# A change to a kernel

A Trainium2 kernel in Tile. Each change is traced through the code before it is run; then its result is given, and at the end why.

## The inputs

The reference program's inputs, by name, type and shape:

~~~text
L0_attn_x: float32 [8, 512, 256]
L0_attn_w_disp: float32 [256, 256]
L0_attn_b_disp: float32 [256]
L0_attn_w_val: float32 [256, 256]
L0_attn_b_val: float32 [256]
L0_attn_rel_pos_emb: float32 [32, 16]
L0_attn_w_state: float32 [16, 16]
L0_attn_b_state: float32 [16]
L0_attn_w_strain: float32 [16, 16]
L0_attn_b_strain: float32 [16]
L0_attn_w_state_i: float32 [16, 16]
L0_attn_w_state_j: float32 [16, 16]
L0_attn_w_pos: float32 [16, 16]
L0_attn_w_bond_out: float32 [16, 1]
L0_attn_b_bond_out: float32 [1]
L0_attn_w_damage: float32 [16, 16]
L0_attn_b_damage: float32 [16]
L0_attn_w_damage_out: float32 [16, 1]
L0_attn_b_damage_out: float32 [1]
L0_attn_w_cproj: float32 [256, 256]
L0_attn_b_cproj: float32 [256]
L0_ffn_gate_w: float32 [256, 64]
L0_ffn_gate_b: float32 [64]
L0_ffn_w1: float32 [64, 256, 1024]
L0_ffn_b1: float32 [64, 1024]
L0_ffn_w2: float32 [64, 1024, 256]
L0_ffn_b2: float32 [64, 256]
L1_attn_Wq: float32 [256, 256]
L1_attn_Wk: float32 [256, 256]
L1_attn_Wv: float32 [256, 256]
L1_attn_Wo: float32 [256, 256]
L1_attn_bo: float32 [256]
L1_attn_rel_emb: float32 [17]
L1_ffn_gate_W: float32 [256, 8]
L1_ffn_W1: float32 [8, 256, 128]
L1_ffn_b1: float32 [8, 128]
L1_ffn_W2: float32 [8, 128, 256]
L1_ffn_b2: float32 [8, 256]
L1_ffn_Ws1: float32 [256, 128]
L1_ffn_bs1: float32 [128]
L1_ffn_Ws2: float32 [128, 256]
L1_ffn_bs2: float32 [256]
L1_ffn_route_scale: float32 []
~~~

## The kernel

This version passes the check below. Parts that the changes do not touch are left out, as marked.

~~~python
from contextlib import ExitStack
import concourse.bass as bass
import concourse.tile as tile
from concourse import mybir
from concourse.masks import make_identity
from concourse._compat import with_exitstack
F32 = mybir.dt.float32
I32 = mybir.dt.int32
U32 = mybir.dt.uint32
AF = mybir.ActivationFunctionType
ALU = mybir.AluOpType
AX = mybir.AxisListType
# ... lines 13 to 15 left out
NB = 8
# ... lines 17 to 20 left out
NTOK = NB * T
# ... lines 22 to 73 left out
def l0_ffn(c, w, tag, between=None):
    nc, tc = c.nc, c.tc
    with ExitStack() as ctx:
# ... lines 77 to 99 left out
        token = numbers("token", NB * NT, -NTOK, P, 1)
# ... lines 101 to 111 left out
        with ExitStack() as rc:
# ... lines 113 to 124 left out
            for b in range(NB):
# ... lines 126 to 184 left out
                before = sp.tile([P, NT, NE0], F32, name="before")
# ... lines 186 to 214 left out
                for i in range(NT):
                    for k in range(TOPK0):
                        nc.tensor.matmul(
                            table, lhsT=sits[:, i * TOPK0 + k, :], rhs=value[:, i, k, :, :],
                            start=(b == 0 and i == 0 and k == 0),
                            stop=(b == NB - 1 and i == NT - 1 and k == TOPK0 - 1),
# ... lines 221 to 229 left out
        with ExitStack() as ec:
# ... lines 231 to 275 left out
            for b in range(NB):
# ... lines 277 to 279 left out
def l0_attn(c, w, tag):
    nc, tc = c.nc, c.tc
    with ExitStack() as ctx:
# ... lines 283 to 390 left out
        before = const.tile([P, P], F32, name="before")
# ... lines 392 to 415 left out
        mv = const.tile([P, NB, NT, 2], F32, name="mv")
        rstd = const.tile([P, NB, NT], F32, name="rstd")
        shift = const.tile([P, NB, NT], F32, name="shift")
# ... lines 419 to 439 left out
        def stats(b):
            for i in range(NT):
                st = sp.tile([P, 6], F32, name="st")
                nc.vector.bn_stats(out=st, in_=c.x[b][:, i, :])
                nc.vector.bn_aggr(out=mv[:, b, i, :], in_=st)
        def deviations(b0, b1):
            nc.scalar.activation(rstd[:, b0:b1], mv[:, b0:b1, :, 1], AF.Sqrt, bias=c.eps)
            nc.vector.reciprocal(out=rstd[:, b0:b1], in_=rstd[:, b0:b1])
            nc.vector.scalar_tensor_tensor(
                out=shift[:, b0:b1], in0=mv[:, b0:b1, :, 0], scalar=-1.0, in1=rstd[:, b0:b1], op0=ALU.mult, op1=ALU.mult
            )
        def norm(b):
            xn = rp.tile([P, NT, D], F32, name="xn")
            for i in range(NT):
                nc.scalar.activation(
                    xn[:, i, :], c.x[b][:, i, :], AF.Identity, bias=shift[:, b, i : i + 1], scale=rstd[:, b, i : i + 1]
                )
            row[b] = {
                "xn": xn, "xnT": rp.tile([P, KC, T], F32, name="xnT"), "zT": rp.tile([P, KC, T], F32, name="zT")
            }
# ... lines 460 to 693 left out
        plan = [
            (-14, norm), (-13, turn, 0), (-12, turn, 1), (-12, add_bias), (-11, means, 0), (-10, means, 1),
# ... lines 696 to 706 left out
        for b in range(NB):
            for k, f, *args in plan:
                slots.setdefault(16 * b + k, []).append((f, b, *args))
        for b in range(2, NB):
            slots.setdefault(b + 2, []).append((stats, b))
        slots.setdefault(NB + 2, []).append((deviations, 2, NB))
        with tc.manual_schedule(engines={nc.tensor.engine, nc.vector.engine, nc.scalar.engine, nc.gpsimd.engine}):
            for b in range(2):
                stats(b)
            deviations(0, 2)
            later = []
            for s in range(min(slots), max(slots) + 2):
                if 0 <= s < 16 * NB:
                    unit_add(s // 16, s % 16)
                if 1 <= s <= 16 * NB:
# ... lines 722 to 725 left out
                if 2 <= s <= 16 * NB + 1:
# ... lines 727 to 742 left out
def l1_ffn_consts(c, w, const):
    nc = c.nc
    k = Ctx()
    def load():
# ... lines 747 to 780 left out
        k.token = numbers("token", NB * NT, 0, P, 1)
# ... lines 782 to 790 left out
def l1_ffn(c, k_, tag, keep, cut_row, spread_first):
# ... lines 792 to 794 left out
    NA = NB * NT
    R = (range(0, cut_row), range(cut_row, NB))
    COUNT = [len(r) * NT for r in R]
    TILES = [2 * n + NE1 - 1 for n in COUNT]
    y_d = [keep["dram"].tile([TILES[h] * P, D], F32, name=f"{tag}_y{h}") for h in range(2)]
    xn_d = [keep["dram"].tile([len(R[h]) * T, D], F32, name=f"{tag}_xn{h}") for h in range(2)]
    def stored(b):
        h = int(b >= cut_row)
        b -= R[h].start
        return xn_d[h][b * T : (b + 1) * T, :].rearrange("(i p) d -> p i d", p=P)
    NROW = len(R[0]) * T
    y2_d = keep["dram"].tile([2 * NROW + P, D], F32, name=f"{tag}_y2")
    slot_i = keep["sbuf"].tile([P, NA, 2], I32, name=f"{tag}_slot")
    half = keep["sbuf"].tile([P, NA, 2], F32, name=f"{tag}_half")
    def fetch(b, i, pool):
        got = pool.tile([P, 2, D], F32, name="got")
        for k in range(2):
            nc.gpsimd.indirect_dma_start(
                out=got[:, k, :], out_offset=None, in_=y_d[b >= cut_row][:, :],
# ... lines 814 to 842 left out
        F.wp, F.xp = pool("we", 4), pool("xe", 6)
        ps4, F.ps, F.ps1 = pool("ps4", 4, space=PSUM), pool("ps", 2, space=PSUM), pool("ps1", 1, space=PSUM)
        F.bank = lambda: ps4.tile([P, T], F32, name="m")
    def stats(b, tiles=range(NT)):
        for i in tiles:
            st = F.sp.tile([P, 6], F32, name="st")
            nc.vector.bn_stats(out=st, in_=c.x[b][:, i, :])
            nc.vector.bn_aggr(out=mv[:, b * NT + i, :], in_=st)
    def deviations(b0, b1_):
        a = slice(b0 * NT, b1_ * NT)
        nc.scalar.activation(rstd[:, a], mv[:, a, 1], AF.Sqrt, bias=c.eps)
        if not F.prompt:
            inverses(b0, b1_)
    def inverses(b0, b1_):
        a = slice(b0 * NT, b1_ * NT)
        nc.vector.reciprocal(out=rstd[:, a], in_=rstd[:, a])
        nc.vector.scalar_tensor_tensor(
            out=shift[:, a], in0=mv[:, a, 0], scalar=-1.0, in1=rstd[:, a], op0=ALU.mult, op1=ALU.mult
        )
    def norm(b, tiles=range(NT), to=None):
        if tiles[0] == 0:
            xn[b] = F.rp.tile([P, NT, D], F32, name="xn") if to is None else to
        for i in tiles:
            n = b * NT + i
            nc.scalar.activation(
                xn[b][:, i, :], c.x[b][:, i, :], AF.Identity, bias=shift[:, n : n + 1], scale=rstd[:, n : n + 1]
            )
        if tiles[-1] == NT - 1:
            nc.sync.dma_start(stored(b), xn[b])
        if not F.prompt:
            nc.gpsimd.tensor_tensor(c.x[b], c.x[b], k_.bs2.unsqueeze(1).to_broadcast([P, NT, D]), ALU.add)
    def bias(b, i):
        nc.gpsimd.tensor_tensor(c.x[b][:, i, :], c.x[b][:, i, :], k_.bs2, ALU.add)
    def turn(b, kc):
        if kc == 0:
            n = b % (len(F.held) + 2)
            xnT[b] = F.held[n] if n < len(F.held) else F.rt.tile([P, KC, T], F32, name="xnT")
        m = F.bank()
        for i in range(NT):
            nc.tensor.transpose(m[:, i * P : (i + 1) * P], xn[b][:, i, kc * P : (kc + 1) * P], c.ident)
        (nc.scalar.copy if kc == 0 or F.prompt else nc.vector.tensor_copy)(xnT[b][:, kc, :], m)
    def gate(b):
        h = int(b >= cut_row)
        m = F.bank()[:, : NT * NE1]
        for i in range(NT):
            for kc in range(KC):
                nc.tensor.matmul(
                    m[:, i * NE1 : (i + 1) * NE1], lhsT=xnT[b][:, kc, i * P : (i + 1) * P],
                    rhs=k_.gate_w[:, kc, :], start=(kc == 0), stop=(kc == KC - 1),
                )
        i0 = (b - R[h].start) * NT
        nc.scalar.copy(lgs[h][:, i0 : i0 + NT, :], m.rearrange("p (i e) -> p i e", e=NE1))
        if not F.hold:
            del xnT[b]
    def share(b):
        if b not in xnT:
            xn[b] = F.rp.tile([P, NT, D], F32, name="xn")
            nc.sync.dma_start(xn[b], stored(b))
            yield
            yield
            for kc in range(KC):
                turn(b, kc)
                yield
        m = F.bank()
        for kc in range(KC):
            nc.tensor.matmul(m, lhsT=k_.ws1[:, kc, :], rhs=xnT[b][:, kc, :], start=(kc == 0), stop=(kc == KC - 1))
        del xnT[b]
        hs = F.hp.tile([P, T], F32, name="hs")
        nc.scalar.activation(hs, m, AF.Gelu, bias=k_.bs1)
        yield
        for i2 in range(2):
            m = F.bank()
            for j in range(2):
                i = 2 * i2 + j
                nc.tensor.matmul(
                    m[:, j * D : (j + 1) * D], lhsT=hs[:, i * P : (i + 1) * P], rhs=k_.ws2, start=True, stop=True
                )
            xs = c.x[b][:, 2 * i2 : 2 * i2 + 2, :]
            nc.vector.scalar_tensor_tensor(
                out=xs, in0=m.rearrange("p (j d) -> p j d", j=2), scalar=0.5, in1=xs, op0=ALU.mult, op1=ALU.add
# ... lines 923 to 934 stand in the diff
                turn(b, 0)
                yield
            if b:
                gate(b - 1)
                yield b - 1
            if b < NB:
# ... lines 941 to 953 stand in the diff
    def shares():
        for b in range(NB - cut_row, NB):
            yield from share(b)
    def choose(h):
        t, lg, n_, n0, tiles = part_of[h], lgs[h], COUNT[h], R[h].start * NT, TILES[h]
        wide = [P, n_, NE1]
        a = slice(n0, n0 + n_)
        def new(name, shape, dtype=F32):
            return F.hp.tile(shape, dtype, name=name if COUNT[0] == COUNT[1] else f"{name}{h}")
        yield
        score = new("score", wide)
        nc.scalar.activation(score, lg, AF.Sigmoid)
        nc.vector.tensor_scalar_mul(score, score, k_.rscale)
        revw = k_.rev.unsqueeze(1).to_broadcast(wide)
        top = new("top", [P, 2, n_])
        hot = [new(f"hot_{k}_", wide) for k in range(2)]
        tmp = new("tmp", wide)
        left = score
        for k in range(2):
            nc.vector.tensor_reduce(out=top[:, k, :], in_=left, axis=AX.X, op=ALU.max)
            nc.vector.tensor_tensor(tmp, left, top[:, k, :].unsqueeze(2).to_broadcast(wide), ALU.is_equal)
            yield
            nc.vector.tensor_tensor(tmp, tmp, revw, ALU.mult)
            first = new(f"first_{k}_", [P, n_])
            nc.vector.tensor_reduce(out=first, in_=tmp, axis=AX.X, op=ALU.max)
            yield
            nc.vector.tensor_tensor(hot[k], revw, first.unsqueeze(2).to_broadcast(wide), ALU.is_equal)
            yield
            if k == 0:
                nc.vector.scalar_tensor_tensor(
                    out=left, in0=hot[0], scalar=-3e38, in1=score, op0=ALU.mult, op1=ALU.add
                )
        chosen = new("chosen", wide)
        nc.vector.tensor_tensor(chosen, hot[0], hot[1], ALU.add)
        m = F.bank()[:, : 2 * n_ * NE1].rearrange("p (w i e) -> p w i e", w=2, e=NE1)
        nc.tensor.matmul(m[:, 0], lhsT=k_.ones, rhs=chosen, start=True, stop=True)
        nc.tensor.matmul(m[:, 1], lhsT=k_.earlier, rhs=chosen, start=True, stop=True)
        if not F.prompt:
            yield
        tot = new("tot", wide)
        rank = new("rank", wide)
        nc.vector.tensor_copy(tot, m[:, 0])
        nc.vector.tensor_copy(rank, m[:, 1])
        ts = new("ts", [P, n_])
        nc.vector.tensor_tensor(ts, top[:, 0, :], top[:, 1, :], ALU.add)
        nc.vector.reciprocal(out=ts, in_=ts)
        nc.vector.tensor_scalar_mul(ts, ts, 0.5)
        nc.vector.tensor_tensor(
            half[:, a].rearrange("p i k -> p k i"), top, ts.unsqueeze(1).to_broadcast([P, 2, n_]), ALU.mult
        )
        yield
        def running(u, n, inner, name):
            s = 1
            while s < n:
                v = new(f"{name}{s.bit_length() % 2}_", [P, n, inner])
                nc.vector.tensor_copy(v[:, :s, :], u[:, :s, :])
                nc.vector.tensor_tensor(v[:, s:, :], u[:, s:, :], u[:, : n - s, :], ALU.add)
                u, s = v, 2 * s
                if s in (4, 8) and inner > 1:
                    yield
            sums[name] = u
        sums = {}
        yield from running(tot, n_, NE1, "run")
        run = sums["run"]
        yield
        n_i = new("n_i", [P, NE1], I32)
        nc.vector.tensor_scalar(n_i, run[:, n_ - 1, :], float(P - 1), None, ALU.add)
        nc.vector.tensor_scalar(n_i, n_i, 7, None, ALU.logical_shift_right)
        need = new("need", [P, NE1, 1])
        nc.vector.tensor_copy(need[:, :, 0], n_i)
        yield
        yield from running(need, NE1, 1, "ends")
        ends = sums["ends"][:, :, 0]
        yield
        base = new("base", [P, NE1])
        nc.vector.tensor_tensor(base, ends, need[:, :, 0], ALU.subtract)
        nc.vector.tensor_scalar_mul(base, base, float(P))
        yield
        at = new("at", wide)
        nc.vector.tensor_tensor(at, run, tot, ALU.subtract)
        nc.vector.tensor_tensor(at, at, rank, ALU.add)
        nc.vector.tensor_tensor(at, at, base.unsqueeze(1).to_broadcast(wide), ALU.add)
        yield
        slot = new("slot", [P, n_, 2])
        for k in range(2):
            nc.vector.tensor_tensor(tmp, at, hot[k], ALU.mult)
            nc.vector.tensor_reduce(out=slot[:, :, k], in_=tmp, axis=AX.X, op=ALU.add)
            yield
        nc.vector.tensor_copy(slot_i[:, a], slot)
        cut_i = new("cut_i", [P, 2, n_, 2], I32)
        nc.vector.tensor_scalar(cut_i[:, 0], slot_i[:, a], 7, None, ALU.logical_shift_right)
        nc.vector.tensor_scalar(cut_i[:, 1], slot_i[:, a], P - 1, None, ALU.bitwise_and)
        cut = new("cut", [P, 2, n_ * 2])
        nc.vector.tensor_copy(cut.rearrange("p n (i k) -> p n i k", k=2), cut_i)
        n = NT
        table = new("table", [P, tiles])
        pend, done = [], []
        spread = F.spread and h == 0
        if spread:
            whose_row = new("whose_row", [P, 2 * n_])
            for k in range(2):
                nc.vector.tensor_scalar(
                    whose_row.rearrange("p (i k) -> p i k", k=2)[:, :, k], k_.token[:, :n_], float(k * NROW + 1), None, ALU.add
                )
        def gather_up():
            while pend:
                m = pend.pop()
                if done:
                    nc.vector.tensor_tensor(table, m, table, ALU.add)
                else:
                    nc.vector.tensor_copy(table, m)
                done.append(m)
        for m0 in range(0, 2 * n_, n):
            sits = F.sp.tile([P, n, P], F32, name="sits")
            nc.vector.tensor_tensor(
# ... lines 1069 to 1075 stand in the diff
                value, k_.iota[:, :tiles].unsqueeze(1).to_broadcast([P, n, tiles]),
                cut[:, 0, m0 : m0 + n].unsqueeze(2).to_broadcast([P, n, tiles]), ALU.is_equal,
            )
            if spread:
                tok = whose_row[:, m0 : m0 + n]
                nc.vector.tensor_tensor(value, value, tok.unsqueeze(2).to_broadcast([P, n, tiles]), ALU.mult)
            else:
# ... lines 1083 to 1088 stand in the diff
                nc.tensor.matmul(m, lhsT=sits[:, j, :], rhs=value[:, j, :], start=(j == 0), stop=(j == n - 1))
            pend.append(m)
            if F.prompt:
                gather_up()
        over = new("over", [P, tiles, NE1])
        nc.vector.tensor_tensor(
            over, ends.unsqueeze(1).to_broadcast([P, tiles, NE1]),
            k_.iota[:, :tiles].unsqueeze(2).to_broadcast([P, tiles, NE1]), ALU.is_le,
        )
        whose = new("whose", [P, tiles])
        nc.vector.tensor_reduce(out=whose, in_=over, axis=AX.X, op=ALU.add)
        gather_up()
        yield
        nc.vector.tensor_scalar_min(whose, whose, float(NE1 - 1))
        nc.vector.tensor_scalar(t["off_i"], whose, float(WE), None, ALU.mult)
        pick = new("pick", [NE1, tiles])
        nc.vector.tensor_scalar(pick, whose[:NE1, :], k_.part[:NE1, :], None, ALU.is_equal)
        yield
        if spread:
            behind = new("behind", [P, 1])
            nc.vector.tensor_scalar(behind, k_.part, float(2 * NROW + 1), None, ALU.add)
            nc.vector.tensor_scalar(whose, table, 0.0, behind, ALU.is_equal, ALU.mult)
            nc.vector.scalar_tensor_tensor(
                out=t["to_i"], in0=table, scalar=-1.0, in1=whose, op0=ALU.add, op1=ALU.add
            )
            nc.vector.tensor_scalar(t["tok_i"], t["to_i"], NROW - 1, None, ALU.bitwise_and)
        else:
            nc.vector.tensor_copy(t["tok_i"], table)
        m = F.bank()[:, :tiles]
        nc.tensor.matmul(m, lhsT=k_.b1, rhs=pick, start=True, stop=True)
        nc.vector.tensor_copy(t["b1t"], m)
        yield
    def lists():
        AHEAD = 4
        xe, we, xeT, bk, hh, late = {}, {}, {}, {}, {}, []
        tiles = [(h, j) for h in range(2) for j in range(TILES[h])]
        N = len(tiles)
        for s in range(-AHEAD, N + 2):
            n = s + AHEAD
            if n < N:
                h, j = tiles[n]
                xe[n] = F.xp.tile([P, D], F32, name="xe")
                nc.gpsimd.indirect_dma_start(
                    out=xe[n], out_offset=None, in_=xn_d[h][:, :],
                    in_offset=bass.IndirectOffsetOnAxis(ap=part_of[h]["tok_i"][:, j : j + 1], axis=0),
                )
            if late:
                n, y = late.pop()
                nc.gpsimd.indirect_dma_start(
                    out=y2_d[:, :], out_offset=bass.IndirectOffsetOnAxis(ap=part_of[0]["to_i"][:, n : n + 1], axis=0),
                    in_=y, in_offset=None,
                )
            n = s
            if 0 <= n < N:
                tp = F.ps.tile([P, T], F32, name="tp")
                for kc in range(KC):
                    nc.tensor.transpose(tp[:, kc * P : (kc + 1) * P], xe[n][:, kc * P : (kc + 1) * P], c.ident)
                del xe[n]
                xeT[n] = F.ep.tile([P, D], F32, name="xeT")
                nc.vector.tensor_copy(xeT[n], tp[:, :D])
            n = s - 2
            if 0 <= n < N:
                h, j = tiles[n]
                yp = bk.pop(n)[:, :D]
                nc.tensor.matmul(yp, lhsT=hh.pop(n), rhs=we[n][:, 2 * P : 2 * P + D], start=True, stop=True)
                y = (F.ys if F.spread else F.ep).tile([P, D], F32, name="y")
                nc.vector.tensor_tensor(y, yp, we.pop(n)[:, 2 * P + D :], ALU.add)
                if F.spread and h == 0:
                    late.append((j, y))
                else:
                    nc.sync.dma_start(y_d[h][j * P : (j + 1) * P, :], y)
            n = s - 1
            if 0 <= n < N:
                h, j = tiles[n]
                bk[n] = F.ps1.tile([P, T], F32, name=f"yp{n % 2}")
                hp = bk[n][:, D : D + P]
                for kc in range(KC):
                    nc.tensor.matmul(
                        hp, lhsT=we[n][:, kc * P : (kc + 1) * P], rhs=xeT[n][:, kc * P : (kc + 1) * P],
                        start=(kc == 0), stop=(kc == KC - 1),
# ... lines 1169 to 1185 left out
    F.read = read
    F.fetch, F.add, F.lists, F.choose, F.rows, F.shares, F.share = fetch, add, lists, choose, rows, shares, share
    F.stats, F.deviations, F.inverses, F.norm, F.bias = stats, deviations, inverses, norm, bias
# ... lines 1189 to 1206 left out
def l1_attn(c, w, tag, const, small, end, dram):
# ... lines 1208 to 1216 left out
    mv = const.tile([P, NB, NT, 2], F32, name="mv")
    rstd = const.tile([P, NB, NT], F32, name="rstd")
    shift = const.tile([P, NB, NT], F32, name="shift")
# ... lines 1220 to 1276 left out
    def stats(b, i):
        st = small.tile([P, 6], F32, name="st")
        nc.vector.bn_stats(out=st, in_=c.x[b][:, i, :])
        nc.vector.bn_aggr(out=mv[:, b, i, :], in_=st)
    def deviations(b0, b1):
        nc.scalar.activation(rstd[:, b0:b1], mv[:, b0:b1, :, 1], AF.Sqrt, bias=c.eps)
# ... lines 1283 to 1287 left out
    def norm(b, i):
        nc.scalar.activation(
            xn[:, i, :], c.x[b][:, i, :], AF.Identity, bias=shift[:, b, i : i + 1], scale=rstd[:, b, i : i + 1]
        )
# ... lines 1292 to 1359 left out
    def ahead(new_bank):
        nonlocal bank
        bank = new_bank
        deviations(0, 1)
# ... lines 1364 to 1366 left out
        for i in range(NT):
            norm(0, i)
# ... lines 1369 to 1386 left out
    def rest(new_bank):
        nonlocal bank
        bank = new_bank
        b = NB - 1
# ... lines 1391 to 1404 left out
    def attend(fetch, add_rows, ready, more=None, each=None):
        nonlocal bank
        with ExitStack() as ctx:
# ... lines 1408 to 1417 left out
            groups = [(b, g) for b in range(NB) for g in range(HG)]
# ... lines 1419 to 1425 left out
            def maxima_pe(s, part):
# ... lines 1427 to 1439 left out
                for j, r in heads(pair):
# ... lines 1441 to 1445 left out
                    elif i:
# ... lines 1447 to 1559 left out
            pieces = [(-25 + i // 2, norm, i) for i in range(NT)]
# ... lines 1561 to 1571 left out
            for b in range(ready, NB):
                even = b - b % 2
                s = 32 * even - (61 if b % 2 else 45)
                for i in range(NT):
# ... lines 1576 to 1578 left out
                    put(s + (3, 9, 11, 17)[i], stats, b, i)
                if b == even:
                    put(32 * b - 27, deviations, b, b + 2)
                    put(32 * b - 26, inverses, b, b + 2)
            for b in range(NB):
                for k, f, *args in pieces:
                    if (b or k >= 0) and not (b == NB - 1 and k >= 48):
# ... lines 1586 to 1629 left out
    a.stats, a.deviations, a.inverses = stats, deviations, inverses
    return a
@with_exitstack
def macaron_kernel(ctx, tc, x, l0a, l0f, l1a, l1f, out):
# ... lines 1634 to 1638 left out
    for b in range(NB):
# ... lines 1640 to 1648 left out
    CUT, READY = NB // 2, 2
# ... lines 1650 to 1654 left out
                "sbuf": ctx.enter_context(c.tc.tile_pool(name=f"{tag}_own", bufs=1)),
# ... lines 1656 to 1661 left out
    with c.tc.tile_pool(name="a2_const", bufs=1) as const, c.tc.tile_pool(name="a2_stats", bufs=2) as small:
        a2 = l1_attn(c, l1a, "a2", const, small, end, dram)
        with ExitStack() as k:
# ... lines 1665 to 1667 left out
            def first_rows():
                got, more = {}, None
                for n in range(READY * NT + 2):
# ... lines 1671 to 1677 left out
                    if n >= 2:
                        b, i = (n - 2) // NT, (n - 2) % NT
                        f3.add(b, i, got.pop(n - 2))
                        a2.stats(b, i)
# ... lines 1682 to 1686 left out
                a2.deviations(1, READY)
# ... lines 1688 to 1697 left out
        with c.tc.tile_pool(name="f4_early", bufs=1) as early:
            f4.rt = f4.hp = f4.sp = early
            f4.prompt, f4.bank = True, a2.bank
            def more(put):
                for s, b in ((96, 0), (160, 2), (224, 4)):
                    for i, t in enumerate((-29, -28, -27, -26)):
                        put(s + t, f4.stats, b, (i,))
                    for i, t in enumerate((1, 1, 3, 4)):
                        put(s + t, f4.stats, b + 1, (i,))
                    put(s + 5, f4.deviations, b, b + 2)
                    put(s + 6, f4.inverses, b, b + 2)
                    for e, norms, turns, gate in ((b, (15, 16), (23, 24), 32), (b + 1, (25, 26), (37, 38), 40)):
                        put(s + norms[0], f4.norm, e, (0, 1), a2.xn)
                        put(s + norms[1], f4.norm, e, (2, 3))
# ... lines 1712 to 1726 left out
    with ExitStack() as k:
# ... lines 1728 to 1732 left out
        def last_rows():
            yield from a2.rest(f4.bank)
            for b in (NB - 2, NB - 1):
                f4.stats(b)
                yield
            f4.deviations(NB - 2, NB)
            for b in (NB - 2, NB - 1):
                f4.norm(b)
# ... lines 1741 to 1776 left out
        with in_order(c):
            run_lists(f4, last_rows(), shares(), first_out(), lambda s: 1 + (s > 0))
            for _ in rows_out(CUT, NB):
                pass
_PREFIXES = ("L0_attn_", "L0_ffn_", "L1_attn_", "L1_ffn_")
_OUT = (NB, T, D)
# ... lines 1783 to 1802 left out
~~~

## The check

Each version is built for the chip and then run in the instruction-level simulator with its race detector on. The run must end, and the outputs must be finite and agree with the reference within bounds. A version can fail by a data race, a semaphore race, a deadlock, NaN or inf, wrong values, a read of memory that it has not written, or a refusal by the build. The simulator fills memory that was never written with NaN and refuses most reads of bytes that still belong to an earlier tile. Tile gives a tile its slot at its first write; tiles of one tag take their slots in the order in which the code first writes them, while other ready work may be reordered; a deadlock over slots is found when the kernel is built.

## Change 1, to the kernel above

~~~diff
--- before.py
+++ after.py
@@ -923,12 +923,11 @@
             )
             yield
     def rows():
-        stats(0)
-        deviations(0, 1)
-        norm(0)
-        for b in range(1, cut_row):
+        for b in range(2):
             stats(b)
             deviations(b, b + 1)
+            if b == 0:
+                norm(0)
         yield
         for b in range(NB + 1):
             if b < NB:
@@ -941,13 +940,16 @@
                 turn(b, 1)
                 yield
             if b + 1 < NB:
-                if b < cut_row:
-                    n = len(R[1])
-                    for e in R[1][max(0, b - 1) * n // (cut_row - 1) : b * n // (cut_row - 1)]:
-                        stats(e)
-                if b + 1 == cut_row:
-                    deviations(cut_row, NB)
                 norm(b + 1)
+                e = b + 2
+                if e < cut_row:
+                    stats(e)
+                    deviations(e, e + 1)
+                elif b < cut_row:
+                    e += b + 2 - cut_row
+                    stats(e)
+                    stats(e + 1)
+                    deviations(e, e + 2)
                 yield
             if cut_row <= b < NB:
                 yield from share(b - cut_row)
@@ -1069,7 +1071,6 @@
                 sits, k_.iota.unsqueeze(1).to_broadcast([P, n, P]),
                 cut[:, 1, m0 : m0 + n].unsqueeze(2).to_broadcast([P, n, P]), ALU.is_equal,
             )
-            gather_up()
             yield
             value = F.sp.tile([P, n, tiles], F32, name="value")
             nc.vector.tensor_tensor(
@@ -1083,6 +1084,7 @@
                 vf = value.rearrange("p (i k) j -> p i (k j)", k=2)
                 tok = k_.token[:, m0 // 2 : (m0 + n) // 2]
                 nc.vector.tensor_tensor(vf, vf, tok.unsqueeze(2).to_broadcast([P, n // 2, 2 * tiles]), ALU.mult)
+            gather_up()
             yield
             m = F.bank()[:, :tiles]
             for j in range(n):
~~~

### Trace

1. The diff, hunk by hunk.
 - Hunk 1, head of `rows()`: stats, deviations and the norm of row 0 are reordered, and only rows 0 and 1 are measured before the first yield. It touches `mv`, `rstd`, `shift`, `st`, `xn` and `c.x`.
 - Hunk 2, loop of `rows()`: the stats of later rows follow `norm(b + 1)`, with a new index `e` and new deviations ranges.
 - Hunk 3, `choose`: `gather_up()` is removed from behind the `sits` compare.
 - Hunk 4, `choose`: `gather_up()` is placed after the `value` products, before the second yield. Hunks 3 and 4 touch `pend`, `table` and PSUM tag `m`.

2. Which row does each trip measure? `CUT, READY = NB // 2, 2` gives 4 with NB = 8. The constructor calls are left out, so 4 is taken as `cut_row`; `rows_out(CUT, NB)` fits it.
 - Head: `stats(0)`, `deviations(0, 1)`, `norm(0)`, `stats(1)`, `deviations(1, 2)`.
 - b = 0: `norm(1)`, then e = 2: `stats(2)`, `deviations(2, 3)`.
 - b = 1: `norm(2)`, then e = 3: `stats(3)`, `deviations(3, 4)`.
 - b = 2: `norm(3)`, then e = 4, not below 4; `e += b + 2 - cut_row` adds 0. Stats 4 and 5, `deviations(4, 6)`.
 - b = 3: `norm(4)`, then e = 5 + 1 = 6. Stats 6 and 7, `deviations(6, 8)`.
 - b = 4 to 6: `norm(5)` to `norm(7)`; both branches are false. b = 7: `b + 1 < NB` is false.
 All eight rows are measured once, and the largest index into `mv` is 7 * NT + 3, the last of NA = NB * NT.

3. Is any norm ahead of its statistics? Row 1 has its deviations in the head, rows 2 and 3 one trip earlier, rows 4 and 5 at b = 2 before `norm(4)` at b = 3, and rows 6 and 7 at b = 3 before `norm(6)` at b = 5. The reciprocal and shift come from `if not F.prompt: inverses(b0, b1_)`. The visible `f4.prompt = True` belongs to the f4 object, whose early rows are scheduled by `more(put)`; the initial value of `prompt` is left out. With it false, `shift` and `rstd` are written before the ACT read, and Tile supplies the cross-engine waits.

4. Could statistics now read an already altered row? `norm(e)` ends with the GpSimd add `c.x[b] + k_.bs2`, in place, so `stats(e)` must come earlier in the program. By step 2 it does: `norm(0)` alters only row 0, after `stats(0)`; at b = 3 `norm(4)` alters row 4, which was measured at b = 2. The other writer is `share(b - cut_row)`, which starts at b = 4 on row 0. The last stats are at b = 3. The write-after-read edge is then one Tile tracks, on the tile `c.x[b]`.

5. Do the partial writes of `rstd` and `shift` disturb reads in flight? `deviations(2, 3)` writes columns 8 to 11 while `norm(1)` reads columns 4 to 7. The bytes are disjoint, and if Tile orders them anyway, the new writer waits for an earlier reader. `norm(0)` on ACT waits for Vector work on row 0 only, which stands before `stats(1)` on Vector. No backward wait arises. The `st` tiles are each written and read by neighbouring Vector instructions, so their slots cannot lock.

6. Does the moved `gather_up()` still sum every part? With n = 4 and n_ = 16, `range(0, 32, 4)` gives 8 trips.
 - Trip 0: `pend` is empty, so nothing happens; the matmul's m0 is appended.
 - Trip 1: after the `value` products, m0 is popped and `tensor_copy(table, m)` is the first write of `table`; then m1 is appended.
 - Trip 4: m3 is added to `table`.
 - Trip 7: m6 is added, m7 appended; the final `gather_up()` after `whose` adds m7.
 `table` is first read after that, in `tensor_copy(t["tok_i"], table)` or the spread branch. In both branches of `if spread` the call is reached: the printed indentation puts it at loop level, after the `else`. The sum and its order are unchanged.

7. Can m be held too long? Before, no yield stood between `pend.append(m)` and its read; now the yield after `sits` does. Another generator may take banks of tag `m` there, and the pool has four: `pool("ps4", 4, space=PSUM)`. Blocking would need the fifth `m` tile to be first written before the read of the first. The printed generators take few per step: `turn` takes one, `gate` one, and `share` one for its first matmul; the `i2` loop takes one per trip and two in all, so even counted together it stays at two. `lists()` draws on `F.ps` and `F.ps1` instead. One held tile plus one or two leaves a slot over. The drivers that interleave them are left out; a single choose step would have to span four bank takes to close a cycle.

8. Does the held tile lock the choose path itself? Trip k's `gather_up` is on Vector after `sits` and `value`. Those two need slots freed by earlier matmuls on PE; those matmuls need only banks whose readers are earlier. At most one m is pending, and it is read before `F.bank()` is called again in the loop. With `F.prompt` set, `gather_up()` still runs straight after the append, so the moved call finds `pend` empty and the single-buffered `early` pool sees the same sequence.

9. Are the moved operands legal? The Vector add takes `m` from PSUM and `table` from SBUF, one PSUM input, as the Trainium skill's PSUM page requires. Each m is a closed group (`start=(j == 0)`, `stop=(j == n - 1)`), and Tile places the wait between its last matmul and the read. No tile, tag or byte is added.

10. Weighing. The riskiest new access is the later PSUM read of m across a yield; four slots and one or two bank takes per printed step cover it. The next is the row arithmetic, exact for `cut_row` = 4 and closed by `e += b + 2 - cut_row`. What remains is an unseen driver or a different cut. The forecast is that the version passes.

Verdict before the run: it passes the check (chance of passing: 89 in 100).

### Result

The version passed the check. It also gave the right result on a Trainium2 chip.

## Why change 1 passed

A near version read memory that it had not written, or went out of bounds:

~~~text
RuntimeError: Attempt to read data for sbuf tensor f3_shift_15359 (id: 2073) accessed memory that's potentially conflicting with
  - dk0_5015 (line 430, id: 770)
  - b1_10554 (line 86, id: 1343)
~~~

From that version to this one:

~~~diff
--- before.py
+++ after.py
@@ -946,5 +946,6 @@
                     stats(e)
                     deviations(e, e + 1)
-                elif (e - cut_row) % 2 == 0 and e < NB and b < cut_row:
+                elif b < cut_row:
+                    e += b + 2 - cut_row
                     stats(e)
                     stats(e + 1)
~~~

In `norm`, the activation reads `shift[:, n : n + 1]` and `rstd[:, n : n + 1]`, so every row needs `stats` and `deviations` earlier in the program. The risk lies in the second half: after `norm(b + 1)`, only the trips with `b < cut_row` measure rows.

With `cut_row` 4 (`CUT` is `NB // 2`; the constructor call is left out), b = 2 gives e = 4 and measures rows 4 and 5. At b = 3, e starts at 5, and `e += b + 2 - cut_row` adds 1, so rows 6 and 7 are measured. All eight rows are ready before their norms.

The near version lacked that line and tested `(e - cut_row) % 2 == 0`. At b = 3 that is 1 % 2, so the branch was skipped; at b = 4, e = 6 is even, but `b < cut_row` is false. Rows 6 and 7 got no `inverses`, and `shift` columns 24 to 31 had no writer in `rows()`. The message fits: a read of `f3_shift_15359` met bytes still belonging to `dk0_5015` and `b1_10554`. The likely reader is `norm(6)`, at b = 5; the message names the tensor, not the instruction.

The deciding rule, that most reads of bytes that still belong to an earlier tile are refused, is the check's, and the message shows it enforced.

The trace in hindsight. Two details are false, and neither bears on the result. In step 1, hunk 1 reorders nothing: the calls up to `deviations(1, 2)` stand in the same order as before, and only those of rows 2 and 3 leave the head. In step 6, `table` is first read by the add in trip 2, which takes `table` as an input, and not after the last `gather_up()`. Step 2 decided it: its trip for b = 3, e = 5 + 1 = 6, is the case the near version missed, and step 3 ties it to `norm(6)` at b = 5. Steps 6 to 8 cover the later `gather_up()`: eight trips, at most one pending bank.

Step 2 took `cut_row` as 4, step 3 took `prompt` as false for these rows, and step 7 bounded the bank takes without the left-out drivers. The pass settles that the interleaving found no slot deadlock in this build. The chip's right result is separate evidence for the run there; the value of `cut_row` is still not printed.

To carry over. When statistics are moved from a block into the loop that uses them, list which rows each trip measures and check that every row is covered before its norm, with care for an index step that a guard can skip.
